# Output-projection weights staged in the last x chunk's buffer, with the closing expert tiles reordered on the tensor, scalar and vector engines

A Trainium2 kernel in raw Bass, reviewed for correctness before it was run.

## The reference

~~~python
import numpy as np
import jax
import jax.numpy as jnp
def _softmax(x, axis=-1):
    return jax.nn.softmax(x, axis=axis)
def _gelu(x):
    return jax.nn.gelu(x, approximate=True)
def _silu(x):
    return jax.nn.silu(x)
def _sigmoid(x):
    return jax.nn.sigmoid(x)
def _layernorm(x, axis=-1, eps=1e-05):
    m = jnp.mean(x, axis=axis, keepdims=True)
    v = jnp.var(x, axis=axis, keepdims=True)
    return (x - m) / jnp.sqrt(v + eps)
def _scatter_add(tgt, idx, src, axis=0):
    return tgt.at[idx].add(src)
def _segment_sum(src, seg, n):
    return jax.ops.segment_sum(src, seg, n)
kernel_name = 'mk_recurrent_d1_jaxref_r4_e008f3'
def setup_inputs(seed: int=0):
    np.random.seed(seed)
    _w = jnp.asarray
    def _L0_attn_setup():
        import jax, jax.numpy as jnp
        import numpy as np
        D_MODEL = 256
        N_STATE = 256
        def _ssm_scan(A, B_x):
            a = jnp.broadcast_to(A, B_x.shape)
            def combine(c1, c2):
                a1, b1 = c1
                a2, b2 = c2
                return (a1 * a2, a2 * b1 + b2)
            _, h = jax.lax.associative_scan(combine, (a, B_x), axis=1)
            return h
        key = jax.random.key(seed)
        k_x, k_A, k_Bw, k_Bb, k_Cw, k_Cb = jax.random.split(key, 6)
        x = jax.random.normal(k_x, (8, 512, D_MODEL), dtype=jnp.float32)
        log_A = jax.random.normal(k_A, (N_STATE,), dtype=jnp.float32) * 0.1 - 1.0
        bnd_B = 1.0 / np.sqrt(D_MODEL)
        B_w = jax.random.uniform(k_Bw, (N_STATE, D_MODEL), minval=-bnd_B, maxval=bnd_B, dtype=jnp.float32)
        B_b = jax.random.uniform(k_Bb, (N_STATE,), minval=-bnd_B, maxval=bnd_B, dtype=jnp.float32)
        bnd_C = 1.0 / np.sqrt(N_STATE)
        C_w = jax.random.uniform(k_Cw, (D_MODEL, N_STATE), minval=-bnd_C, maxval=bnd_C, dtype=jnp.float32)
        C_b = jax.random.uniform(k_Cb, (D_MODEL,), minval=-bnd_C, maxval=bnd_C, dtype=jnp.float32)
        return {'x': x, 'log_A': log_A, 'B_w': B_w, 'B_b': B_b, 'C_w': C_w, 'C_b': C_b}
    _L0_attn_in = _L0_attn_setup()
    def _L0_ffn_setup():
        import jax, jax.numpy as jnp
        import numpy as np
        B, S, H, I, E, TOP_K = (1, 512, 256, 512, 8, 2)
        key = jax.random.key(seed)
        ks = jax.random.split(key, 6)
        x = jax.random.normal(ks[0], (B, S, H), dtype=jnp.float32)
        Wr = jax.random.normal(ks[1], (H, E), dtype=jnp.float32) * (1.0 / np.sqrt(H))
        br = jnp.zeros((E,), dtype=jnp.float32)
        W1 = jax.random.normal(ks[2], (E, H, I), dtype=jnp.float32) * (1.0 / np.sqrt(H))
        W3 = jax.random.normal(ks[3], (E, H, I), dtype=jnp.float32) * (1.0 / np.sqrt(H))
        W2 = jax.random.normal(ks[4], (E, I, H), dtype=jnp.float32) * (1.0 / np.sqrt(I))
        return {'x': x, 'Wr': Wr, 'br': br, 'W1': W1, 'W3': W3, 'W2': W2}
    _L0_ffn_in = _L0_ffn_setup()
    _d = {'L0_attn_x': _L0_attn_in['x'], 'L0_attn_log_A': _L0_attn_in['log_A'], 'L0_attn_B_w': _L0_attn_in['B_w'], 'L0_attn_B_b': _L0_attn_in['B_b'], 'L0_attn_C_w': _L0_attn_in['C_w'], 'L0_attn_C_b': _L0_attn_in['C_b'], 'L0_ffn_Wr': _L0_ffn_in['Wr'], 'L0_ffn_br': _L0_ffn_in['br'], 'L0_ffn_W1': _L0_ffn_in['W1'], 'L0_ffn_W3': _L0_ffn_in['W3'], 'L0_ffn_W2': _L0_ffn_in['W2']}
    _x0 = _d['L0_attn_x']
    _d['L0_attn_x'] = jax.random.normal(jax.random.fold_in(jax.random.key(seed), 1), (8, 1024, 256), dtype=_x0.dtype)
    del _x0
    return _d
def reference(L0_attn_x, L0_attn_log_A, L0_attn_B_w, L0_attn_B_b, L0_attn_C_w, L0_attn_C_b, L0_ffn_Wr, L0_ffn_br, L0_ffn_W1, L0_ffn_W3, L0_ffn_W2):
    def _L0_attn_ref(x, log_A, B_w, B_b, C_w, C_b):
        import jax, jax.numpy as jnp
        import numpy as np
        D_MODEL = 256
        N_STATE = 256
        def _ssm_scan(A, B_x):
            a = jnp.broadcast_to(A, B_x.shape)
            def combine(c1, c2):
                a1, b1 = c1
                a2, b2 = c2
                return (a1 * a2, a2 * b1 + b2)
            _, h = jax.lax.associative_scan(combine, (a, B_x), axis=1)
            return h
        A = jax.nn.sigmoid(log_A)
        B_x = jnp.einsum('btd,nd->btn', x, B_w) + B_b
        h = _ssm_scan(A, B_x)
        y = jnp.einsum('btn,dn->btd', h, C_w) + C_b
        return y
    def _L0_ffn_ref(x, Wr, br, W1, W3, W2):
        import jax, jax.numpy as jnp
        import numpy as np
        B, S, H, I, E, TOP_K = (1, 512, 256, 512, 8, 2)
        logits = jnp.einsum('bsh,he->bse', x, Wr) + br
        routing_weights, expert_indices = jax.lax.top_k(logits, TOP_K)
        routing_weights = jax.nn.softmax(routing_weights, axis=-1)
        c = jnp.sum(jax.nn.one_hot(expert_indices, E, dtype=x.dtype) * routing_weights[..., None], axis=-2)
        gate = jnp.einsum('bsh,ehi->besi', x, W1)
        up = jnp.einsum('bsh,ehi->besi', x, W3)
        h = jax.nn.silu(gate) * up
        y = jnp.einsum('besi,eih->besh', h, W2)
        out = jnp.einsum('bse,besh->bsh', c, y)
        return out
    x = L0_attn_x
    xn = _layernorm(x, axis=-1)
    s = _L0_attn_ref(xn, L0_attn_log_A, L0_attn_B_w, L0_attn_B_b, L0_attn_C_w, L0_attn_C_b)
    g = _silu(_L0_ffn_ref(xn, L0_ffn_Wr, L0_ffn_br, L0_ffn_W1, L0_ffn_W3, L0_ffn_W2))
    x = x + s * g
    return x
_drawn_inputs = setup_inputs
def setup_inputs(seed=0):
    import zlib
    import numpy as np
    out = dict(_drawn_inputs(seed))
    spreads = {'L0_ffn_br': (0.0, 0.293)}
    factors = {'L0_attn_log_A': 64.0, 'L0_attn_B_b': 8.0, 'L0_attn_C_b': 6.491}
    for name, (base, spread) in spreads.items():
        noise = np.random.default_rng([zlib.crc32(name.encode()), seed]).standard_normal(out[name].shape)
        drawn = base * np.exp(spread * noise) if base else spread * noise
        out[name] = jnp.asarray(drawn.astype(out[name].dtype))
    for name, factor in factors.items():
        out[name] = (out[name] * factor).astype(out[name].dtype)
    return out
~~~

## The kernel before

This version passed the check below.

Parts that the change does not touch are left out, as marked.

~~~python
from contextlib import ExitStack, contextmanager
import concourse.bass as bass
from concourse import mybir
P = 128
BATCH, SEQ, D = 8, 1024, 256
E, I = 8, 512
N_STATE = 256
EPS = 1e-5
T = BATCH * SEQ
TILES = T // P
CT = 4
CHUNKS = TILES // CT
CW = CT * P
KD = D // P
ROW = D + 2
KI = I // P
KN = N_STATE // P
TW = 2 * P
PAIR_TILES = 2 * T // TW
ODD_TILES = E - 1
SLOT_TILES = 2 * PAIR_TILES + ODD_TILES + 1
GROUP = 8
assert PAIR_TILES == GROUP * (ODD_TILES + 1)
SWITCH_AT, COLUMN_AT, PAIR_EXPERT_AT, ODD_EXPERT_AT, SWITCHES_AT, PLAN = 0, PAIR_TILES, 136, 145, 153, 154
LOADED_AGAIN = range(4, 16)
PAIRS = 2 * TILES
W_COLS = 2 * KD * I + KI * D
W3_AT, W2_AT = KD * I, 2 * KD * I
W_PARTS = ((0, KD * I), (W3_AT, KD * I), (W2_AT, KI * D))
LO_AT = W2_AT
LN_GROUPS = ((0, 1), (1, 2)) + tuple((c, c + 2) for c in range(2, CHUNKS, 2))
LN_GROUP = [n for n, (a, b) in enumerate(LN_GROUPS) for c in range(a, b)]
SECOND_USE, FIRST_USE = CHUNKS - 2, 4
LOADS_FIRST = 8
DVE_TILES = [(0,) if c % 2 == 0 else () for c in range(CHUNKS - 2)] + [(0, 1), (0, 1, 2)]
POOL_TILES = [(1,) if c % 2 == 0 else (0, 1) for c in range(CHUNKS - 2)] + [(), (3,)]
ACT_TILES = [(2, 3)] * (CHUNKS - 1) + [()]
DVE_DONE, POOL_DONE, ACT_DONE = ([sum(1 for t in of[:c + 1] if t) for c in range(CHUNKS)] for of in (DVE_TILES, POOL_TILES, ACT_TILES))
Q = 32
LOWEST = -3.0e38
XG_RING, Y_RING, OH_RING = 4, 2, 3
LAST_PARTS = ((0, 2 * D, 5), (2 * D, D, 7), (3 * D, D, 0))
S_BANKS = ((0, 1), (2, 3), (4, 6), (5, 7))
HALVES = 2 * (CHUNKS - 1)
PARKED, PARKED_LOW = 8, 2
PARKED_IN = range(11, 14)
ON_DVE = range(19, HALVES, 2)
PLACED = 9
LAST_PREPARED = 24
ZERO_PARTS = 4
BX_ORDER = (0, 1, 2, 3, 6, 4, 5, *range(7, CHUNKS))
BX_EARLY, BX_BEFORE, BX_AFTER = 5, 10, 14
BX_BESIDE = (0, 1, 3, 5, 6, 7, 9, 11)
BX_KEPT_AT = (3, 4, 5, 7, 8, 9, 11, 13)
EARLY_BANKS = (5, 7)
BATCH_TILES = 4
BATCHES = TILES // BATCH_TILES
# ... lines 58 to 61 left out
def build(nc, x, log_A, B_w, B_b, C_w, C_b, Wr, br, W1, W3, W2, out):
    f32, f32r, bf16, i32 = mybir.dt.float32, mybir.dt.float32r, mybir.dt.bfloat16, mybir.dt.int32
    ALU, ACT, AX = mybir.AluOpType, mybir.ActivationFunctionType, mybir.AxisListType
    x_v = x.rearrange("b (j p) d -> p (b j) d", p=P)
    out_v = out.rearrange("b (j p) d -> p (b j) d", p=P)
    xn_rows = nc.dram_tensor("xn_rows", [T + TW, ROW], f32).ap()
    xn_v = xn_rows[0:T, 0:D].rearrange("(j p) d -> p j d", p=P)
    weights_v = xn_rows[0:T, D:ROW].rearrange("(j p) k -> p j k", p=P)
    y_rows = nc.dram_tensor("y_rows", [T + TW, D], f32).ap()
    y_v = y_rows[0:T, :].rearrange("(j p) d -> p j d", p=P)
    ctx = ExitStack()
    with ctx:
        def sb(name, shape, dt, where=ctx):
            return where.enter_context(nc.sbuf_tensor(name, shape, dt))
        def sem(name):
            return ctx.enter_context(nc.semaphore(name))
# ... lines 78 to 89 left out
        with ExitStack() as head:
            xnT = sb("xnT", [P, CHUNKS, KD, CW], f32, head)
            scratch = sb("scratch", [P, 2 * CT * D], f32, head)
            BwT = sb("BwT", [P, KD, N_STATE], f32, head)
            Wr_sb = sb("Wr_sb", [P, KD, E], f32, head)
            Wr_q = sb("Wr_q", [P, KD, Q], f32, head)
# ... lines 96 to 99 left out
            br_sb = sb("br_sb", [P, E], f32, head)
            eps_sb = sb("eps_sb", [P, 1], f32, head)
            zero_bf = sb("zero_bf", [P, 2 * SLOT_TILES], bf16, head)
        with ExitStack() as mid:
            raw = sb("raw", [P, W_COLS], f32, mid)
            W_sb = sb("W_sb", [P, 2 * W_COLS], f32r, mid)
            xg = sb("xg", [P, XG_RING, 2, ROW], f32, mid)
            hbuf = sb("hbuf", [P, KI * TW], f32, mid)
            parts = sb("parts", [P, 5360], f32r, mid)
            y_sb = sb("y_sb", [P, Y_RING, 2, D], f32, mid)
            y_low = sb("y_low", [P, 2, D], f32, mid)
            ident_r = sb("ident_r", [P, P], f32r, mid)
            w_slot = sb("w_slot", [P, SLOT_TILES], f32, mid)
        with ExitStack() as tail:
            Cb_all = sb("Cb_all", [P, D], f32, tail)
            Cw_raw = sb("Cw_raw", [P, KD, N_STATE], f32, tail)
            CwT = sb("CwT", [P, KN * D], f32, tail)
            parked = sb("parked", [P, PARKED_LOW * 2 * D], f32, tail)
            pad_to_weights = sb("pad_to_weights", [P, W_COLS - 2 * KN * D - D - PARKED_LOW * 2 * D], f32, tail)
            yy = sb("yy", [P, CHUNKS, CT * D], f32, tail)
        late_x.close()
        with ExitStack() as odd:
            odd_raw = sb("odd_raw", [P, W_COLS], f32, odd)
            odd_W = sb("odd_W", [P, 2 * W_COLS], f32r, odd)
            odd_xh = sb("odd_xh", [P, KD * P], f32r, odd)
            odd_xl = sb("odd_xl", [P, KD * P], f32r, odd)
            odd_h = sb("odd_h", [P, I], f32, odd)
            odd_hh = sb("odd_hh", [P, I], f32r, odd)
            odd_hl = sb("odd_hl", [P, I], f32r, odd)
            odd_y = sb("odd_y", [P, D], f32, odd)
            odd_y_low = sb("odd_y_low", [P, D], f32, odd)
            odd_xg = sb("odd_xg", [P, ROW], f32, odd)
        with ExitStack() as planning:
            odd_weights = sb("odd_weights", [P, 3 * W_COLS], f32, planning)
            plan_work = sb("plan_work", [P, 2 * KD * P + 3 * I], f32, planning)
        del pad_to_weights, odd_weights
        def x_of(c):
            first = LOADED_AGAIN[0]
            x_c, at = (x_kept, c) if c < first else (x_late, c - first)
            return x_c[:, at * CT:(at + 1) * CT, :]
        X_STEP, H_STEP = 288, 1040
# ... lines 141 to 182 left out
        ENDS = PAIRS + 4
# ... lines 184 to 209 left out
        EXT = PAIR_TILES + 4
# ... lines 211 to 217 left out
        bank = [ctx.enter_context(nc.psum_tensor(f"bank{n}", [P, 512], f32)) for n in range(8)]
# ... lines 219 to 251 left out
        ident_r_ready = sem("ident_r_ready")
        raw_loaded = [sem(f"raw_loaded{n}") for n in (1, 3, 2)]
        w_high = [sem(f"w_high{n}") for n in (1, 3, 2)]
        w_low = [sem(f"w_low{n}") for n in (1, 3, 2)]
        xg_loaded = [sem(f"xg_loaded{q}") for q in range(XG_RING)]
        xT_psum, xh_ready, xl_ready = sem("xT_psum"), sem("xh_ready"), sem("xl_ready")
        gate_psum, up_psum, silu_ready, h_ready = sem("gate_psum"), sem("up_psum"), sem("silu_ready"), sem("h_ready")
        hh_ready, hl_ready = sem("hh_ready"), sem("hl_ready")
        tile_done, y_low_ready, y_ready = sem("tile_done"), sem("y_low_ready"), sem("y_ready")
        slot_weighed, choice_ready = sem("slot_weighed"), sem("choice_ready")
        y_stored = [sem(f"y_stored{q}") for q in range(Y_RING)]
        scan_done = sem("scan_done")
        c_loaded, CwT_psum = sem("c_loaded"), sem("CwT_psum")
        CwT_ready = sem("CwT_ready")
        y_loaded = [sem(f"y_loaded{c}") for c in range(CHUNKS)]
        s_psum = sem("s_psum")
        g_ready, u_ready, out_ready = sem("g_ready"), sem("u_ready"), sem("out_ready")
        out_stored = sem("out_stored")
        Cb_all_loaded, biased = sem("Cb_all_loaded"), sem("biased")
        last_gated, last_added, x_added = sem("last_gated"), sem("last_added"), sem("x_added")
        def h_half(g0, q):
            return h_sb[:, bass.ds(g0 * SEQ, KN * SEQ)].rearrange("p (m s) -> p m s", m=KN)[:, :, q * CW:(q + 1) * CW]
        def wait_apart(eng, semaphore, value):
            eng.wait_ge(semaphore, value)
            eng.sem_inc(waits_passed, 1)
        def added_by_pool(halves):
            return sum(half not in ON_DVE for half in range(halves))
        def w_part(n, low, of=W_sb):
            at, cols = W_PARTS[n]
            if n == 2:
                return of[:, 2 * at:2 * (at + cols)].rearrange("p (k s d) -> p k s d", k=KI, s=2)[:, :, low, :]
            return of[:, low * LO_AT + at:low * LO_AT + at + cols]
        def raw_part(n, of=raw):
            at, cols = W_PARTS[n]
            return of[:, at:at + cols].rearrange("p (k d) -> p k d", k=KI) if n == 2 else of[:, at:at + cols]
        W_v = (W1.rearrange("e (k p) i -> p e k i", p=P), W3.rearrange("e (k p) i -> p e k i", p=P),
# ... lines 288 to 297 left out
        def _(eng):
            def load_x(c):
                eng.dma_start(x_of(c), x_v[:, c * CT:(c + 1) * CT, :]).then_inc(x_loaded[c], 16)
            def store_xn(c):
                wait_xn(eng, c)
                eng.dma_start(xn_v[:, c * CT:(c + 1) * CT, :], xn_of(c)).then_inc(xn_stored[c // 2], 16)
            for c in range(LOADS_FIRST):
                load_x(c)
            for c in range(CHUNKS):
                store_xn(c)
                if c + LOADS_FIRST < CHUNKS:
                    load_x(c + LOADS_FIRST)
            def zero_rows():
                eng.wait_ge(zeros_ready, 1)
                for n in range(ZERO_PARTS):
                    j = TILES // ZERO_PARTS
                    eng.dma_start(y_v[:, n * j:(n + 1) * j, :], zeros[:, 0:D].unsqueeze(1).broadcast_to([P, j, D])).then_inc(rows_zeroed, 16)
                for rows in (xn_rows, y_rows):
                    cols = rows.shape[1]
                    eng.dma_start(rows[T:T + TW, :].rearrange("(t p) d -> p t d", p=P),
                                  zeros[:, 0:cols].unsqueeze(1).broadcast_to([P, 2, cols])).then_inc(rows_zeroed, 16)
            zero_rows()
            eng.wait_ge(bx_psum, 2 * (BX_ORDER.index(2) + 1))
            for n in range(3):
                if n == 2:
                    eng.wait_ge(rows_zeroed, 16 * (ZERO_PARTS + 2))
                load_w(eng, n, 0).then_inc(raw_loaded[n], 16)
            eng.wait_ge(odd_stored, 16 * ODD_TILES)
            for c in LOADED_AGAIN:
                load_x(c)
            eng.wait_ge(tile_done, PAIR_TILES)
            for q in range(Y_RING):
                eng.wait_ge(y_stored[q], 32 * len(range(q, PAIR_TILES, Y_RING)))
            for c in range(CHUNKS):
                if c == PARKED_IN[0]:
                    eng.wait_ge(u_ready, PARKED)
                eng.dma_start(yy[:, c, :].rearrange("p (t d) -> p t d", t=CT), y_v[:, c * CT:(c + 1) * CT, :]).then_inc(y_loaded[c], 16)
            for c in range(CHUNKS - 1):
                eng.wait_ge(out_ready, added_by_pool(2 * c + 2))
                if 2 * c + 1 in ON_DVE:
                    eng.wait_ge(x_added, ON_DVE.index(2 * c + 1) + 1)
                eng.dma_start(out_v[:, c * CT:(c + 1) * CT, :], x_of(c)).then_inc(out_stored, 16)
            for n, (at, cols, b) in enumerate(LAST_PARTS):
                t, j = slice(at // D, (at + cols) // D), (CHUNKS - 1) * CT + at // D
                eng.wait_ge(last_added, n + 1)
                eng.dma_start(out_v[:, j:j + cols // D, :], x_of(CHUNKS - 1)[:, t, :]).then_inc(out_stored, 16)
            eng.wait_ge(out_stored, 16 * (CHUNKS - 1 + len(LAST_PARTS)))
        @block.gpsimd
        def _(eng):
            done = [0]
            def link(ins):
# ... lines 349 to 411 left out
            def switches_of(a, b):
# ... lines 413 to 415 left out
                link(eng.tensor_tensor(switched, switched, now, ALU.mult))
                eng.tensor_copy(plan[:, SWITCH_AT + a:SWITCH_AT + b], switched).then_inc(plan_ready, 1)
            first = XG_RING
            count(odds_until[:, 0:first], plan_no[:, 1:first + 1], odd_from)
# ... lines 420 to 508 left out
            def scatter(i):
                wait_apart(eng, y_ready, i + 1)
                if i % GROUP == 0 and i:
                    eng.wait_ge(odd_stored, 16 * (i // GROUP))
                elif i:
                    eng.wait_ge(y_stored[(i - 1) % Y_RING], 32 * ((i - 1) // Y_RING + 1))
# ... lines 515 to 559 left out
        def _(eng):
# ... lines 561 to 563 left out
            eng.dma_start(Bb_sb[:, :], B_b.rearrange("(m p) -> p m", p=P), allow_slow_non_contiguous=True).then_inc(small_loaded, 16)
            eng.dma_start(br_sb[:, :], br.rearrange("(a e) -> a e", a=1).broadcast_to([P, E])).then_inc(small_loaded, 16)
            def keep_xnT(c):
                eng.wait_ge(xnT_psum, c + 1)
# ... lines 568 to 570 left out
            def keep_logits(g):
                eng.wait_ge(router_done, g + 1)
                if g >= 2:
                    eng.wait_ge(logits_psum, g - 1)
                eng.activation(logitsT[:, g % 2 * CW:(g % 2 + 1) * CW], ps_logitsT[:, :], ACT.Copy).then_inc(logitsT_ready, 1)
            def take_root(n):
                a, b = LN_GROUPS[n]
# ... lines 578 to 593 left out
            eng.wait_ge(BwT_psum, 1)
            eng.activation(BwT[:, :, :], bank[5][:, :].rearrange("p (k n) -> p k n", k=KD), ACT.Copy).then_inc(BwT_ready, 1)
            eng.wait_ge(small_loaded, 64)
            eng.activation(Wr_q[:, :, 0:E], Wr_sb[:, :, :], ACT.Copy).then_inc(Wr_ready, 1)
            def keep_bx(pos, m):
                c = BX_ORDER[pos]
# ... lines 600 to 639 left out
            def high(n):
                eng.activation(w_part(n, 0), raw_part(n), ACT.Copy).then_inc(w_high[n], 1)
            def switch_at(i):
                if isinstance(i, int) and i == XG_RING:
                    eng.wait_ge(plan_ready, 6)
                return planned(eng, SWITCH_AT + i, E - 1)
            def load_next(n, switch):
                e = planned(eng, PAIR_EXPERT_AT + switch, E - 1)
                wait_apart(eng, w_low[n], switch)
                load_w(eng, n, e).then_inc(raw_loaded[n], 16)
            def high_if(switch, n):
                with eng.If(switch > 0):
                    eng.wait_ge(raw_loaded[n], switch * 16 + 16)
                    high(n)
                    for m in ((), (0, 1), (2,))[n]:
                        load_next(m, switch + 1)
            eng.wait_ge(xn_dve_ready, DVE_DONE[CHUNKS - 1])
            eng.wait_ge(xn_pool_ready, POOL_DONE[CHUNKS - 1])
            eng.activation(ident_r[:, :], ident[:, :], ACT.Copy).then_inc(ident_r_ready, 1)
            eng.wait_ge(table_psum, 1)
            for n in range(3):
                eng.wait_ge(raw_loaded[n], 16)
                high(n)
            eng.wait_ge(tables_ready, 1)
# ... lines 664 to 669 left out
            def x_high(i, to=xh):
                eng.wait_ge(xT_psum, i + 1)
                eng.activation(to, ps_xT[:, :].rearrange("p (k n) -> p k n", k=KD), ACT.Copy).then_inc(xh_ready, 1)
            def silu(i, n):
                if not isinstance(i, int) or i:
                    eng.wait_ge(hl_ready, 2 * i + (n - 1))
                eng.wait_ge(gate_psum, 2 * i + (n + 1))
                eng.activation(hbuf[:, n * 512:(n + 1) * 512], ps_gate[n][:, :], ACT.Silu).then_inc(silu_ready, 1)
            def h_high(i, r, n):
                eng.wait_ge(h_ready, 2 * i + (n + 1))
                eng.activation(hh[r][:, n * 512:(n + 1) * 512], hbuf[:, n * 512:(n + 1) * 512], ACT.Copy).then_inc(hh_ready, 1)
            def keep_y_low(i):
                eng.wait_ge(slot_weighed, i + 1)
                for t in range(2):
                    eng.activation(y_low[:, t, :], ps_y[t][:, D:2 * D], ACT.Identity, scale=w_slot[:, bass.ds(2 * i + t, 1)]).then_inc(y_low_ready, 1)
            def keep_C():
                eng.wait_ge(CwT_psum, 1)
                eng.activation(CwT[:, :], bank[6][:, :], ACT.Copy).then_inc(CwT_ready, 1)
            def odd_load(j):
                wait_apart(eng, odd_plan_ready, 1)
# ... lines 690 to 694 left out
            def odd_high(j, n):
                eng.wait_ge(odd_raw_loaded, 48 * j + 48)
                eng.activation(w_part(n, 0, odd_W), raw_part(n, odd_raw), ACT.Copy).then_inc(odd_w_high, 1)
            def odd_piece(n, j):
                if n == 4:
                    eng.wait_ge(odd_xT_psum, j + 1)
                    eng.activation(odd_xh[:, :], ps_odd[:, 0:KD * P], ACT.Copy).then_inc(odd_xh_ready, 1)
                elif n in (5, 6):
                    eng.wait_ge(odd_up_psum, 2 * j + (n - 4))
                    eng.activation(odd_h[:, (n - 5) * D:(n - 4) * D], ps_odd[:, 0:D], ACT.Silu).then_inc(odd_silu_ready, 1)
                elif n == 7:
                    eng.wait_ge(odd_hT_psum, j + 1)
                    eng.activation(odd_hh[:, :], ps_odd[:, :], ACT.Copy).then_inc(odd_hh_ready, 1)
            def odd_keep_y_low(j):
                eng.wait_ge(odd_weighed, j + 1)
                eng.wait_ge(odd_done, j + 1)
                eng.activation(odd_y_low[:, :], ps_odd[:, D:2 * D], ACT.Identity, scale=w_slot[:, 2 * PAIR_TILES:2 * PAIR_TILES + 1]).then_inc(odd_y_low_ready, 1)
            def expert_step(i, n, y=True, gate=True, xT=True, odd=None, odd_ended=None):
                r = n % 2
                if y:
# ... lines 715 to 717 left out
                if y:
                    eng.wait_ge(tile_done, i)
                    keep_y_low(i - 1)
                    high_if(switch, 2)
# ... lines 722 to 746 left out
            for n in range(2):
                high_if(switch, n)
            switch = switch_at(1)
            for half in range(2):
                silu(0, half)
            high_if(switch, 0)
            x_high(1)
            for half in range(2):
                h_high(0, 0, half)
            high_if(switch, 1)
            switch = switch_at(0)
            load_next(2, 1)
            high_if(switch, 2)
            for n in range(GROUP):
                expert_step(n, n, y=n > 0, odd=0)
            with loop(eng, 1, ODD_TILES, 1) as j:
                for n in range(GROUP):
                    expert_step(j * GROUP + n, n, odd=j, odd_ended=j - 1 if n == 0 else None)
            last = PAIR_TILES - 1
            for n in range(GROUP - 2):
                expert_step(last - 7 + n, n, odd_ended=ODD_TILES - 1 if n == 0 else None)
            switched = planned(eng, SWITCHES_AT, E - 1)
            for n in range(2):
                eng.wait_ge(raw_loaded[n], switched * 16 + 32)
            eng.dma_start(Cb_all[:, :], C_b.rearrange("(a n) -> a n", a=1).broadcast_to([P, D])).then_inc(Cb_all_loaded, 16)
            eng.dma_start(Cw_raw[:, :, :], C_w.rearrange("(k p) n -> p k n", p=P)).then_inc(c_loaded, 16)
            expert_step(last - 1, GROUP - 2, xT=False)
            keep_C()
            expert_step(last, GROUP - 1, gate=False, xT=False)
            eng.wait_ge(tile_done, PAIR_TILES)
            keep_y_low(last)
            wait_apart(eng, raw_loaded[2], switched * 16 + 32)
            for c in range(CHUNKS):
                eng.wait_ge(y_loaded[c], 16)
                eng.activation(yy[:, c, :], yy[:, c, :], ACT.Silu).then_inc(g_ready, 1)
        @block.vector
        def _(eng):
            done = [0]
            def link(ins, between=lambda: None):
                done[0] += 1
                ins.then_inc(dve_step, 1)
                between()
                eng.wait_ge(dve_step, done[0])
            def tiles(v):
                return v.rearrange("p (j e) -> p j e", e=E)
            def per_tile(v):
                return v.unsqueeze(2).broadcast_to([P, v.shape[1], E])
            def per_expert(v, n=TILES):
                return v.unsqueeze(1).broadcast_to([P, n, E])
            br_tiles = br_sb[:, :].unsqueeze(1).broadcast_to([P, CT * 4, E]).rearrange("p (c t) e -> p c t e", c=4)
            def take_logits(g):
                eng.wait_ge(logits_psum, g + 1)
# ... lines 799 to 948 left out
            def low(n):
                eng.tensor_tensor(w_part(n, 1), raw_part(n), w_part(n, 0).bitcast(f32), ALU.subtract).then_inc(w_low[n], 1)
            def switch_at(i):
                if isinstance(i, int) and i == XG_RING:
                    eng.wait_ge(plan_ready, 6)
                return planned(eng, SWITCH_AT + i, E - 1)
            def low_if(switch, n):
                with eng.If(switch > 0):
                    eng.wait_ge(w_high[n], switch + 1)
                    low(n)
            def weigh(at, rows, column):
# ... lines 960 to 989 left out
            def odd_add_y(j):
# ... lines 991 to 993 left out
                eng.scalar_tensor_tensor(out=odd_y[:, :], in0=ps_odd[:, 0:D], scalar=w_slot[:, odd_slot], in1=odd_y_low[:, :], op0=ALU.mult,
                                         op1=ALU.add).then_inc(odd_y_ready, 1)
            def mul_up(i, n):
                eng.wait_ge(silu_ready, 2 * i + (n + 1))
                eng.wait_ge(up_psum, 2 * i + (n + 1))
                half = hbuf[:, n * 512:(n + 1) * 512]
                eng.tensor_tensor(half, half, ps_up[n][:, :], ALU.mult).then_inc(h_ready, 1)
            def h_low(i, r, n):
                cols = slice(n * 512, (n + 1) * 512)
                eng.wait_ge(hh_ready, 2 * i + (n + 1))
                eng.tensor_tensor(hl[r][:, cols], hbuf[:, cols], hh[r][:, cols].bitcast(f32), ALU.subtract).then_inc(hl_ready, 1)
            def add_y(i, r, stored):
                for t in range(2):
                    eng.wait_ge(y_low_ready, 2 * i + (t + 1))
# ... lines 1008 to 1011 left out
                last.then_inc(y_ready, 1)
            def expert_step(i, n, stored=None, switched=True, w2=True, gate=True, xT=True, odd=None, odd_ended=None):
                r = n % 2
                if switched:
# ... lines 1016 to 1056 left out
            count(owner, plan_no[:, PAIR_TILES:EXT], pair_ends[:, 0:E - 1], owner_compared)
            eng.tensor_tensor_scan(odd_ends, plan_no[:, 1:2].broadcast_to([P, E]), odd_of, 0.0, ALU.mult, ALU.add).then_inc(counts_ready, 1)
            eng.wait_ge(w_high[2], 1)
            low(2)
# ... lines 1061 to 1070 left out
            def scan(i0, n):
                h_b = h_sb[:, bass.ds(i0 * (KN * SEQ // 4), KN * SEQ)]
                at = n * CW
                if n % 2:
                    eng.wait_ge(scan_done, i0 + n)
                eng.tensor_tensor_scan(h_b[:, at:at + CW], A_sb[:, n // 2:n // 2 + 1].broadcast_to([P, CW]),
                                       h_b[:, at:at + CW], h_b[:, at - 1:at] if n % 2 else 0.0,
                                       ALU.mult, ALU.add).then_inc(scan_done, 1)
            def in_ring(n):
                return (n - 1) // 2 * 32
            for n in range(GROUP):
                expert_step(n, n, stored=in_ring(n) or None, w2=n > 0, odd=0)
                scan(n // 4 * 4, n % 4)
            scan_groups = 4 * BATCH // GROUP
            with loop(eng, 1, scan_groups, 1) as j:
                for n in range(GROUP):
                    expert_step(j * GROUP + n, n, j * (16 * GROUP) + in_ring(n), odd=j, odd_ended=j - 1 if n == 0 else None)
                    scan(j * GROUP + n // 4 * 4, n % 4)
            with loop(eng, scan_groups, ODD_TILES, 1) as j:
                for n in range(GROUP):
                    expert_step(j * GROUP + n, n, j * (16 * GROUP) + in_ring(n), odd=j, odd_ended=j - 1 if n == 0 else None)
            last = PAIR_TILES - 1
            for n in range(GROUP - 2):
                i = last - 7 + n
                expert_step(i, n, 16 * (i - n) + in_ring(n), odd_ended=ODD_TILES - 1 if n == 0 else None)
            switched = planned(eng, SWITCHES_AT, E - 1)
            expert_step(last - 1, GROUP - 2, 16 * (last - 7) + in_ring(GROUP - 2), xT=False)
            expert_step(last, GROUP - 1, 16 * (last - 7) + in_ring(GROUP - 1), gate=False, xT=False)
            def place(half):
                return half // 2, half % 2 * 2 * D, S_BANKS[half // 2 % 4][half % 2]
            def biased_sum(half):
                b = place(half)[2]
                if half >= PARKED:
                    return bank[b][:, :]
                if half < PARKED_LOW:
                    return parked[:, half * 2 * D:(half + 1) * 2 * D]
                at = (half - PARKED_LOW) % 2 * 2 * D
                return yy[:, PARKED_IN[(half - PARKED_LOW) // 2], at:at + 2 * D]
            def add_bias(half):
                b = place(half)[2]
                eng.wait_ge(s_psum, half + 1)
                eng.tensor_tensor(biased_sum(half).rearrange("p (t d) -> p t d", d=D), bank[b][:, :].rearrange("p (t d) -> p t d", d=D),
                                  Cb_all[:, :].unsqueeze(1).broadcast_to([P, 2, D]), ALU.add).then_inc(biased, 1)
            def apply(half):
                c, at, _ = place(half)
                two = yy[:, c, at:at + 2 * D]
                eng.wait_ge(g_ready, c + 1)
                eng.wait_ge(biased, half + 1)
                eng.tensor_tensor(biased_sum(half) if half in ON_DVE else two, two, biased_sum(half), ALU.mult).then_inc(u_ready, 1)
            def add_x(half):
# ... lines 1121 to 1125 left out
            def last_rows(at, cols):
                return x_of(CHUNKS - 1).rearrange("p t d -> p (t d)")[:, at:at + cols]
            def prepare_last():
                eng.wait_ge(g_ready, CHUNKS)
                weighed = parked[:, 0:CT * D]
                link(eng.tensor_tensor(weighed.rearrange("p (t d) -> p t d", d=D), yy[:, CHUNKS - 1, :].rearrange("p (t d) -> p t d", d=D),
                                       Cb_all[:, :].unsqueeze(1).broadcast_to([P, CT, D]), ALU.mult))
                eng.wait_ge(x_loaded[CHUNKS - 1], 32)
                link(eng.tensor_tensor(last_rows(0, CT * D), weighed, last_rows(0, CT * D), ALU.add))
            def apply_last(n):
                at, cols, b = LAST_PARTS[n]
                part = yy[:, CHUNKS - 1, at:at + cols]
                eng.wait_ge(s_psum, HALVES + n + 1)
                eng.tensor_tensor(part, part, bank[b][:, 0:cols], ALU.mult).then_inc(last_gated, 1)
            def add_last(n):
                at, cols, _ = LAST_PARTS[n]
                eng.wait_ge(last_gated, n + 1)
                eng.tensor_tensor(last_rows(at, cols), yy[:, CHUNKS - 1, at:at + cols], last_rows(at, cols), ALU.add).then_inc(last_added, 1)
            for n in (1, 2):
                wait_apart(eng, raw_loaded[n], switched * 16 + 32)
            eng.wait_ge(Cb_all_loaded, 16)
            for half in range(2):
                add_bias(half)
            add_y(last, 1, 16 * (last - 7) + in_ring(GROUP))
            for half in range(2, PLACED):
                add_bias(half)
            ahead = PLACED
            for half in range(HALVES - 1):
                apply(half)
                if half == LAST_PREPARED:
                    prepare_last()
                if ahead < HALVES and (half % 2 and half > 1 or ahead <= half + 2):
                    add_bias(ahead)
                    ahead += 1
                if half in ON_DVE:
                    add_x(half)
# ... lines 1162 to 1164 left out
            add_x(HALVES - 1)
            for n in range(1, len(LAST_PARTS)):
                apply_last(n)
                add_last(n)
        @block.tensor
        def _(eng):
# ... lines 1171 to 1271 left out
            for pos in range(BX_BEFORE, BX_AFTER):
# ... lines 1273 to 1278 left out
                make_bx(pos, between=some_batches)
            eng.matmul(ps_val[:, 0:2 * SLOT_TILES], zero_bf[:, 0:P], zero_bf[:, :], start=False, stop=True).then_inc(table_psum, 1)
            for pos in range(BX_AFTER, CHUNKS - 1):
                make_bx(pos)
# ... lines 1283 to 1290 left out
            def product(o, w_at, done, high_x=xh, low_x=xl):
                for m in range(KI):
# ... lines 1293 to 1300 left out
                    if m % 2:
                        last.then_inc(done, 1)
            def gate(i):
                eng.wait_ge(silu_ready, 2 * i)
                eng.wait_ge(xl_ready, i + 1)
                product(ps_gate, 0, gate_psum)
            def up(i):
                eng.wait_ge(h_ready, 2 * i)
                eng.wait_ge(hl_ready, 2 * i)
                product(ps_up, W3_AT, up_psum)
            def down(i, r, first=False):
                eng.wait_ge(hl_ready, 2 * i + 2)
                if first:
# ... lines 1314 to 1316 left out
                for t in range(2):
                    for k in range(KI):
# ... lines 1319 to 1321 left out
                        last = eng.matmul(ps_y[t][:, 0:D], h_l, W_sb[:, at:at + D], start=False, stop=k == KI - 1)
                last.then_inc(tile_done, 1)
            def odd_transpose_x(j):
                eng.wait_ge(odd_xg_loaded, 16 * j + 16)
# ... lines 1326 to 1351 left out
            def odd_down(j):
                eng.wait_ge(odd_hl_ready, j + 1)
                eng.wait_ge(odd_w_low, 3 * j + 3)
                for k in range(KI):
                    at = 2 * (W2_AT + k * D)
                    eng.matmul(ps_odd[:, :], odd_hh[:, k * P:(k + 1) * P], odd_W[:, at:at + 2 * D], start=k == 0, stop=False)
                    last = eng.matmul(ps_odd[:, 0:D], odd_hl[:, k * P:(k + 1) * P], odd_W[:, at:at + D], start=False, stop=k == KI - 1)
                last.then_inc(odd_done, 1)
            def odd_piece(n, j):
                if n == 3:
                    odd_transpose_x(j)
                elif n in (4, 5):
                    odd_gate_up(j, n - 4)
                elif n == 6:
                    odd_transpose_h(j)
                elif n == 7:
                    odd_down(j)
            def transpose_C():
                eng.wait_ge(c_loaded, 16)
                eng.wait_ge(odd_y_ready, ODD_TILES)
                for m in range(KN):
                    for k in range(KD):
                        last = eng.transpose(bank[6][:, m * D + k * P:m * D + (k + 1) * P], Cw_raw[:, k, m * P:(m + 1) * P], ident[:, :])
                last.then_inc(CwT_psum, 1)
            eng.wait_ge(ident_r_ready, 1)
            transpose_x(0, 32)
            bx_half(CHUNKS - 1, 1)
            eng.wait_ge(bx_ready, 2 * CHUNKS - 2)
            eng.wait_ge(xl_ready, 1)
            product(ps_gate, 0, gate_psum, first_xh, first_xl)
            transpose_x(1, 32)
            eng.wait_ge(bx_ready, 2 * CHUNKS)
            product(ps_up, W3_AT, up_psum, first_xh, first_xl)
            def step(j, n, first=False):
                i = j * GROUP + n
                gate(i + 1)
                up(i + 1)
                transpose_x((n + 2) % XG_RING, j * (GROUP // XG_RING * 32) + ((n + 2) // XG_RING * 32 + 32))
                down(i, n % 2, first=first)
            for n in range(GROUP):
                step(0, n, first=n == 0)
                odd_piece(n, 0)
            with loop(eng, 1, ODD_TILES, 1) as j:
                for n in range(GROUP):
                    step(j, n)
                    odd_piece(n, j)
            last = PAIR_TILES - 1
            for n in range(GROUP - 2):
                step(ODD_TILES, n)
            gate(last)
            up(last)
            transpose_C()
            down(last - 1, 0)
            def states_out(c):
                h_g = h_half(c // 2 * 2, c % 2)
                for n, (at, cols, b) in enumerate(LAST_PARTS if c == CHUNKS - 1 else ((0, 2 * D, S_BANKS[c % 4][0]), (2 * D, 2 * D, S_BANKS[c % 4][1]))):
                    reused = 2 * (CHUNKS - len(S_BANKS)) if n == 2 else 2 * (c - len(S_BANKS)) + n
                    if reused in ON_DVE:
                        eng.wait_ge(x_added, ON_DVE.index(reused) + 1)
                    elif reused >= PARKED:
                        eng.wait_ge(u_ready, reused + 1)
                    elif reused >= 0:
                        eng.wait_ge(biased, reused + 1)
                    for t in range(at // D, (at + cols) // D):
                        o = bank[b][:, t * D - at:(t + 1) * D - at]
                        for m in range(KN):
                            last = eng.matmul(o, h_g[:, m, t * P:(t + 1) * P], CwT[:, m * D:(m + 1) * D],
                                              start=m == 0, stop=m == KN - 1)
                    last.then_inc(s_psum, 1)
            eng.wait_ge(scan_done, 4 * BATCH)
            eng.wait_ge(CwT_ready, 1)
            eng.wait_ge(silu_ready, 2 * PAIR_TILES)
            states_out(0)
            down(last, 1)
            for c in range(1, CHUNKS):
                if c == 3:
                    eng.wait_ge(y_ready, PAIR_TILES)
                states_out(c)
_INS = ["L0_attn_x", "L0_attn_log_A", "L0_attn_B_w", "L0_attn_B_b", "L0_attn_C_w", "L0_attn_C_b",
        "L0_ffn_Wr", "L0_ffn_br", "L0_ffn_W1", "L0_ffn_W3", "L0_ffn_W2"]
def kernel(**inputs):
    import numpy as np
    import concourse.bacc as bacc
    from concourse.bass_utils import run_bass_kernel_spmd
    nc = bacc.Bacc("TRN2", target_bir_lowering=False, num_devices=1)
    arrays, args = {}, []
    for name in _INS:
        a = np.ascontiguousarray(inputs[name])
        arrays[name] = a
        args.append(nc.dram_tensor(name, a.shape, mybir.dt.from_np(a.dtype), kind="ExternalInput").ap())
    out = nc.dram_tensor("out", [BATCH, SEQ, D], mybir.dt.float32, kind="ExternalOutput").ap()
# ... lines 1443 to 1445 left out
~~~

## The change

The change loads `C_w` and `C_b` early from the sync queue, as soon as the odd tiles are stored. It parks them in the SBUF of x chunk 15, whose reload is held back until both have been consumed. With the load out of the scalar engine's way, the last two expert steps are written out by hand. `down(last - 1)` and the transpose of C now run before `up(last)`, and the first state product is split around `down(last)`, so that the engines wait less on each other in the tail.

~~~diff
--- before.py
+++ after.py
@@ -111,12 +111,11 @@
             ident_r = sb("ident_r", [P, P], f32r, mid)
             w_slot = sb("w_slot", [P, SLOT_TILES], f32, mid)
         with ExitStack() as tail:
             Cb_all = sb("Cb_all", [P, D], f32, tail)
-            Cw_raw = sb("Cw_raw", [P, KD, N_STATE], f32, tail)
             CwT = sb("CwT", [P, KN * D], f32, tail)
             parked = sb("parked", [P, PARKED_LOW * 2 * D], f32, tail)
-            pad_to_weights = sb("pad_to_weights", [P, W_COLS - 2 * KN * D - D - PARKED_LOW * 2 * D], f32, tail)
+            pad_to_weights = sb("pad_to_weights", [P, W_COLS - KN * D - D - PARKED_LOW * 2 * D], f32, tail)
             yy = sb("yy", [P, CHUNKS, CT * D], f32, tail)
         late_x.close()
         with ExitStack() as odd:
             odd_raw = sb("odd_raw", [P, W_COLS], f32, odd)
@@ -266,10 +265,13 @@
         y_loaded = [sem(f"y_loaded{c}") for c in range(CHUNKS)]
         s_psum = sem("s_psum")
         g_ready, u_ready, out_ready = sem("g_ready"), sem("u_ready"), sem("out_ready")
         out_stored = sem("out_stored")
-        Cb_all_loaded, biased = sem("Cb_all_loaded"), sem("biased")
+        Cb_all_ready, biased = sem("Cb_all_ready"), sem("biased")
         last_gated, last_added, x_added = sem("last_gated"), sem("last_added"), sem("x_added")
+        late_rows = x_of(CHUNKS - 1).rearrange("p t d -> p (t d)")
+        Cw_raw = late_rows[:, 0:KD * N_STATE].rearrange("p (k n) -> p k n", k=KD)
+        Cb_raw = late_rows[:, KD * N_STATE:KD * N_STATE + D]
         def h_half(g0, q):
             return h_sb[:, bass.ds(g0 * SEQ, KN * SEQ)].rearrange("p (m s) -> p m s", m=KN)[:, :, q * CW:(q + 1) * CW]
         def wait_apart(eng, semaphore, value):
             eng.wait_ge(semaphore, value)
@@ -322,15 +324,20 @@
                 if n == 2:
                     eng.wait_ge(rows_zeroed, 16 * (ZERO_PARTS + 2))
                 load_w(eng, n, 0).then_inc(raw_loaded[n], 16)
             eng.wait_ge(odd_stored, 16 * ODD_TILES)
-            for c in LOADED_AGAIN:
+            eng.dma_start(Cw_raw, C_w.rearrange("(k p) n -> p k n", p=P)).then_inc(c_loaded, 16)
+            eng.dma_start(Cb_raw, C_b.rearrange("(a n) -> a n", a=1).broadcast_to([P, D])).then_inc(c_loaded, 16)
+            for c in LOADED_AGAIN[:-1]:
                 load_x(c)
             eng.wait_ge(tile_done, PAIR_TILES)
             for q in range(Y_RING):
                 eng.wait_ge(y_stored[q], 32 * len(range(q, PAIR_TILES, Y_RING)))
             for c in range(CHUNKS):
                 if c == PARKED_IN[0]:
+                    eng.wait_ge(CwT_ready, 1)
+                    eng.wait_ge(Cb_all_ready, 1)
+                    load_x(CHUNKS - 1)
                     eng.wait_ge(u_ready, PARKED)
                 eng.dma_start(yy[:, c, :].rearrange("p (t d) -> p t d", t=CT), y_v[:, c * CT:(c + 1) * CT, :]).then_inc(y_loaded[c], 16)
             for c in range(CHUNKS - 1):
                 eng.wait_ge(out_ready, added_by_pool(2 * c + 2))
@@ -765,15 +772,25 @@
             last = PAIR_TILES - 1
             for n in range(GROUP - 2):
                 expert_step(last - 7 + n, n, odd_ended=ODD_TILES - 1 if n == 0 else None)
             switched = planned(eng, SWITCHES_AT, E - 1)
+            switch = switch_at(last - 1)
+            eng.wait_ge(tile_done, last - 1)
+            keep_y_low(last - 2)
+            high_if(switch, 2)
+            switch = switch_at(last)
+            for half in range(2):
+                silu(last, half)
             for n in range(2):
-                eng.wait_ge(raw_loaded[n], switched * 16 + 32)
-            eng.dma_start(Cb_all[:, :], C_b.rearrange("(a n) -> a n", a=1).broadcast_to([P, D])).then_inc(Cb_all_loaded, 16)
-            eng.dma_start(Cw_raw[:, :, :], C_w.rearrange("(k p) n -> p k n", p=P)).then_inc(c_loaded, 16)
-            expert_step(last - 1, GROUP - 2, xT=False)
+                wait_apart(eng, raw_loaded[n], switched * 16 + 32)
             keep_C()
-            expert_step(last, GROUP - 1, gate=False, xT=False)
+            eng.wait_ge(tile_done, last)
+            keep_y_low(last - 1)
+            high_if(switch, 2)
+            for half in range(2):
+                h_high(last, 1, half)
+            eng.wait_ge(c_loaded, 32)
+            eng.activation(Cb_all[:, :], Cb_raw, ACT.Copy).then_inc(Cb_all_ready, 1)
             eng.wait_ge(tile_done, PAIR_TILES)
             keep_y_low(last)
             wait_apart(eng, raw_loaded[2], switched * 16 + 32)
             for c in range(CHUNKS):
@@ -1093,10 +1110,17 @@
             for n in range(GROUP - 2):
                 i = last - 7 + n
                 expert_step(i, n, 16 * (i - n) + in_ring(n), odd_ended=ODD_TILES - 1 if n == 0 else None)
             switched = planned(eng, SWITCHES_AT, E - 1)
-            expert_step(last - 1, GROUP - 2, 16 * (last - 7) + in_ring(GROUP - 2), xT=False)
-            expert_step(last, GROUP - 1, 16 * (last - 7) + in_ring(GROUP - 1), gate=False, xT=False)
+            low_if(switch_at(last - 1), 2)
+            add_y(last - 2, 1, 16 * (last - 7) + in_ring(GROUP - 2))
+            switch = switch_at(last)
+            add_y(last - 1, 0, 16 * (last - 7) + in_ring(GROUP - 1))
+            low_if(switch, 2)
+            for half in range(2):
+                mul_up(last, half)
+            for half in range(2):
+                h_low(last, 1, half)
             def place(half):
                 return half // 2, half % 2 * 2 * D, S_BANKS[half // 2 % 4][half % 2]
             def biased_sum(half):
                 b = place(half)[2]
@@ -1142,9 +1166,9 @@
                 eng.wait_ge(last_gated, n + 1)
                 eng.tensor_tensor(last_rows(at, cols), yy[:, CHUNKS - 1, at:at + cols], last_rows(at, cols), ALU.add).then_inc(last_added, 1)
             for n in (1, 2):
                 wait_apart(eng, raw_loaded[n], switched * 16 + 32)
-            eng.wait_ge(Cb_all_loaded, 16)
+            eng.wait_ge(Cb_all_ready, 1)
             for half in range(2):
                 add_bias(half)
             add_y(last, 1, 16 * (last - 7) + in_ring(GROUP))
             for half in range(2, PLACED):
@@ -1366,9 +1390,9 @@
                     odd_transpose_h(j)
                 elif n == 7:
                     odd_down(j)
             def transpose_C():
-                eng.wait_ge(c_loaded, 16)
+                eng.wait_ge(c_loaded, 32)
                 eng.wait_ge(odd_y_ready, ODD_TILES)
                 for m in range(KN):
                     for k in range(KD):
                         last = eng.transpose(bank[6][:, m * D + k * P:m * D + (k + 1) * P], Cw_raw[:, k, m * P:(m + 1) * P], ident[:, :])
@@ -1398,14 +1422,16 @@
             last = PAIR_TILES - 1
             for n in range(GROUP - 2):
                 step(ODD_TILES, n)
             gate(last)
+            down(last - 1, 0)
+            transpose_C()
             up(last)
-            transpose_C()
-            down(last - 1, 0)
-            def states_out(c):
+            def states_out(c, parts=slice(None)):
                 h_g = h_half(c // 2 * 2, c % 2)
                 for n, (at, cols, b) in enumerate(LAST_PARTS if c == CHUNKS - 1 else ((0, 2 * D, S_BANKS[c % 4][0]), (2 * D, 2 * D, S_BANKS[c % 4][1]))):
+                    if n not in range(len(LAST_PARTS))[parts]:
+                        continue
                     reused = 2 * (CHUNKS - len(S_BANKS)) if n == 2 else 2 * (c - len(S_BANKS)) + n
                     if reused in ON_DVE:
                         eng.wait_ge(x_added, ON_DVE.index(reused) + 1)
                     elif reused >= PARKED:
@@ -1420,10 +1446,11 @@
                     last.then_inc(s_psum, 1)
             eng.wait_ge(scan_done, 4 * BATCH)
             eng.wait_ge(CwT_ready, 1)
             eng.wait_ge(silu_ready, 2 * PAIR_TILES)
-            states_out(0)
+            states_out(0, slice(0, 1))
             down(last, 1)
+            states_out(0, slice(1, 2))
             for c in range(1, CHUNKS):
                 if c == 3:
                     eng.wait_ge(y_ready, PAIR_TILES)
                 states_out(c)
~~~

## The check

The check is the build for the chip, then a run in the instruction-level simulator with its race detector on. The run must end, and the outputs must be finite and agree with the reference within bounds. The ways it can end:

A. it passes
B. a data race: two accesses to the same memory (SBUF, PSUM or DRAM) that nothing orders, a PSUM bank conflict among them
C. a semaphore race: a wait that different increments can meet, or an increment or clear that is not ordered with a wait and can change what the wait sees
D. deadlock or hang: instructions wait on each other for ever, whether the build finds the cycle, the simulator stops, or the run times out
E. NaN or inf turns up in an output or on the way
F. wrong values: finite, but they differ from the reference by more than the check allows
G. a read of memory that was never written or still holds another tile's data, or an access out of bounds
H. the build refuses the kernel: no space, an operand or instruction that the hardware rules do not allow, or a check of the builder such as low-precision accumulation
I. the chip stops the program with an error

## The review, before the run

**Staging in x chunk 15.** `Cw_raw` and `Cb_raw` are columns 0–511 and 512–767 of `x_of(15)`, which is offset 11264 in the late x buffer. From the visible sizes, `odd_y`, `odd_y_low` and `odd_xg` lie there (11264, 11520, 11776).
- The sync engine writes after `eng.wait_ge(odd_stored, 16 * ODD_TILES)`. The last odd store follows the add that reads `odd_y_low`, and that follows `odd_weighed` and `odd_done`. The old reload of chunk 15 used the same wait.
- The reload must follow both readers. The PE transposes lead to `CwT_psum`, then `CwT_ready`; the ACT copy leads to `Cb_all_ready`. The sync engine waits for both before `load_x(CHUNKS - 1)`.
- `prepare_last` still waits for `x_loaded[15]` at 32. It runs at half 24; the reload is issued before the chunk-11 load of `yy`. There is no cycle.

**`c_loaded`.** Two DMAs give 32, and both waiters ask for 32, so no partial count is trusted.

**Tail layout over `raw`.** 256 + 512 + 1024 + 1280 = 3072 = `W_COLS`, so `yy` still starts at `W_sb`.
- `parked` moves from columns 1280–2303 to 768–1791, so it now touches the W1 part. The vector engine still waits only for `raw_loaded` 1 and 2.
- This is closed transitively. ACT does `wait_apart(eng, raw_loaded[n], ...)` for n = 0 and 1 before the copy that raises `Cb_all_ready`, and the vector engine waits for that before `add_bias(0)`.
- `CwT` and `Cb_all` lie wholly in W1, and ACT writes them after the same waits.

**Order of the last tiles (last = 63).**
- PE: gate(63), down(62), transpose_C, up(63), state part 0, down(63), state part 1.
- ACT: y_low(61), W2 high for 62, silu(63), keep_C, y_low(62), W2 high for 63, h_high(63), Cb copy, y_low(63).
- DVE: W2 low for 62, add_y(61), add_y(62), W2 low for 63, mul_up(63), h_low(63), add_bias(0) and (1), add_y(63).
- keep_C needs down(62), which needs add_y(61), which needs y_low(61), already issued. `load_next` inside `high_if(switch, 2)` blocks on DVE's low, which sits behind add_y(62); its y_low(62) precedes the block. `add_bias(1)` needs down(63), which needs h_low(63), earlier on DVE. No circle.

**W2 visibility.** On DVE, low for 63 now follows add_y(62). down(63) waits `hl_ready` 128, whose increments come after that low. For tile 62, low still precedes add_y(61). This relies on a `y_ready` wait in the hidden part of `down`, which single-buffered `ps_y` needs anyway.

**Ring counts.** add_y(61), (62), (63) pass 960, 992, 992, equal to 32·(i//2). Parities 1, 0, 1 match, and `hh[1]`/`hl[1]` match `down(last, 1)`.

**PSUM.** Bank 6 is rewritten after `odd_y_ready` 7, and chunk 2 reuses it after `CwT_ready`. Banks 0 and 1 are free at `silu_ready` 128. Chunk 1 comes after down(63), hence after mul_up(63). Chunk 3 still waits `y_ready` 64.

**`s_psum` split.** `range(3)[slice(0, 1)]` and `[slice(1, 2)]` give one increment each, in the old order; the default covers all three parts of chunk 15.

**Buffers in flight.** silu(63) waits for `hl_ready` 125/126 before writing `hbuf`. y_low(62) follows down(62). Halves 2–7 go into `yy` only after state chunk 1, hence after down(63) has read `parts`.

**Numerics.** The ACT copy of `C_b` is fp32 to fp32. All shapes match.

**Least trust.** The hand-written replacement of `expert_step`, whose body is partly hidden. If `weigh` for tile 62 or 63 had lived outside the `xT` branch, `slot_weighed` would fall short and ACT would hang. It most likely goes with the x rows two tiles ahead, which `xT=False` already skipped in both replaced calls.

Chances: A 81, B 6, C 2, D 6, E 1, F 2, G 1, H 1, I 0.
Forecast: A.

## The result

The version passed the check.

## An earlier try

An earlier version of this change failed with a data race:

~~~text
RaceCondition: Single-core race (core 0)
WRITE(yy) without proper synchronization with prior op READ(y_sb) that updates y_stored1 to 96, but this WRITE only waited on y_stored1 >= 64. Both are SDMA packets (numbered per (queue, engine) ring, over the whole run, in the order their producers registered them): prior is packets on SWDGE queue 0 (qPoolDynamic) engines 0,1,2,3,4,5,6,7,8,9,10,11,12,13,14,15 (#33 on engine 0); current is packets on HWDGE queue of Activation (qActDynamicHW) engines 0,1,2,3,4,5,6,7,8,9,10,11,12,13,14,15 (#14 on engine 0): different DMA queues, and nothing but a waited semaphore orders packets across queues. Re [cut]
Prior Instruction I-810 :  PL DMACopy out=[dt.float32@y_rows_set:[[256, 8448], [1, 256]]] in=[dt.float32@y_sb_set+768:[[1024, 128], [1, 256]], dt.int32@token_at_set+11:[[136, 128], [1, 1]], R[Pool_val_8447_808]] queue=qPoolDynamic mode=Copy oob_is_err=True cce_op=AluOpType.add single_packet=False ant_dge_precooked=False  update:S[y_stored1]+=16
[cut]
~~~

From that version to this one:

~~~diff
--- before.py
+++ after.py
@@ -126,20 +126,18 @@
             odd_hh = sb("odd_hh", [P, I], f32r, odd)
             odd_hl = sb("odd_hl", [P, I], f32r, odd)
             odd_y = sb("odd_y", [P, D], f32, odd)
             odd_y_low = sb("odd_y_low", [P, D], f32, odd)
             odd_xg = sb("odd_xg", [P, ROW], f32, odd)
         with ExitStack() as planning:
             odd_weights = sb("odd_weights", [P, 3 * W_COLS], f32, planning)
             plan_work = sb("plan_work", [P, 2 * KD * P + 3 * I], f32, planning)
         del pad_to_weights, odd_weights
-        Cw_raw = yy[:, CHUNKS - 1, 0:KD * N_STATE].rearrange("p (k n) -> p k n", k=KD)
-        Cb_raw = yy[:, CHUNKS - 1, KD * N_STATE:KD * N_STATE + D]
         def x_of(c):
             first = LOADED_AGAIN[0]
             x_c, at = (x_kept, c) if c < first else (x_late, c - first)
             return x_c[:, at * CT:(at + 1) * CT, :]
         X_STEP, H_STEP = 288, 1040
         def x_part(at):
             return parts[:, at:at + KD * X_STEP].rearrange("p (k n) -> p k n", k=KD)[:, :, 0:TW]
         def h_part(at):
             return [parts[:, at + r * H_STEP:at + r * H_STEP + KI * TW] for r in range(2)]
@@ -264,18 +262,21 @@
         scan_done = sem("scan_done")
         c_loaded, CwT_psum = sem("c_loaded"), sem("CwT_psum")
         CwT_ready = sem("CwT_ready")
         y_loaded = [sem(f"y_loaded{c}") for c in range(CHUNKS)]
         s_psum = sem("s_psum")
         g_ready, u_ready, out_ready = sem("g_ready"), sem("u_ready"), sem("out_ready")
         out_stored = sem("out_stored")
         Cb_all_ready, biased = sem("Cb_all_ready"), sem("biased")
         last_gated, last_added, x_added = sem("last_gated"), sem("last_added"), sem("x_added")
+        late_rows = x_of(CHUNKS - 1).rearrange("p t d -> p (t d)")
+        Cw_raw = late_rows[:, 0:KD * N_STATE].rearrange("p (k n) -> p k n", k=KD)
+        Cb_raw = late_rows[:, KD * N_STATE:KD * N_STATE + D]
         def h_half(g0, q):
             return h_sb[:, bass.ds(g0 * SEQ, KN * SEQ)].rearrange("p (m s) -> p m s", m=KN)[:, :, q * CW:(q + 1) * CW]
         def wait_apart(eng, semaphore, value):
             eng.wait_ge(semaphore, value)
             eng.sem_inc(waits_passed, 1)
         def added_by_pool(halves):
             return sum(half not in ON_DVE for half in range(halves))
         def w_part(n, low, of=W_sb):
             at, cols = W_PARTS[n]
@@ -318,25 +319,30 @@
                     eng.dma_start(rows[T:T + TW, :].rearrange("(t p) d -> p t d", p=P),
                                   zeros[:, 0:cols].unsqueeze(1).broadcast_to([P, 2, cols])).then_inc(rows_zeroed, 16)
             zero_rows()
             eng.wait_ge(bx_psum, 2 * (BX_ORDER.index(2) + 1))
             for n in range(3):
                 if n == 2:
                     eng.wait_ge(rows_zeroed, 16 * (ZERO_PARTS + 2))
                 load_w(eng, n, 0).then_inc(raw_loaded[n], 16)
             eng.wait_ge(odd_stored, 16 * ODD_TILES)
-            for c in LOADED_AGAIN:
+            eng.dma_start(Cw_raw, C_w.rearrange("(k p) n -> p k n", p=P)).then_inc(c_loaded, 16)
+            eng.dma_start(Cb_raw, C_b.rearrange("(a n) -> a n", a=1).broadcast_to([P, D])).then_inc(c_loaded, 16)
+            for c in LOADED_AGAIN[:-1]:
                 load_x(c)
             eng.wait_ge(tile_done, PAIR_TILES)
             for q in range(Y_RING):
                 eng.wait_ge(y_stored[q], 32 * len(range(q, PAIR_TILES, Y_RING)))
             for c in range(CHUNKS):
                 if c == PARKED_IN[0]:
+                    eng.wait_ge(CwT_ready, 1)
+                    eng.wait_ge(Cb_all_ready, 1)
+                    load_x(CHUNKS - 1)
                     eng.wait_ge(u_ready, PARKED)
                 eng.dma_start(yy[:, c, :].rearrange("p (t d) -> p t d", t=CT), y_v[:, c * CT:(c + 1) * CT, :]).then_inc(y_loaded[c], 16)
             for c in range(CHUNKS - 1):
                 eng.wait_ge(out_ready, added_by_pool(2 * c + 2))
                 if 2 * c + 1 in ON_DVE:
                     eng.wait_ge(x_added, ON_DVE.index(2 * c + 1) + 1)
                 eng.dma_start(out_v[:, c * CT:(c + 1) * CT, :], x_of(c)).then_inc(out_stored, 16)
             for n, (at, cols, b) in enumerate(LAST_PARTS):
                 t, j = slice(at // D, (at + cols) // D), (CHUNKS - 1) * CT + at // D
@@ -754,36 +760,34 @@
             x_high(1)
             for half in range(2):
                 h_high(0, 0, half)
             high_if(switch, 1)
             switch = switch_at(0)
             load_next(2, 1)
             high_if(switch, 2)
             for n in range(GROUP):
                 expert_step(n, n, y=n > 0, odd=0)
-            eng.dma_start(Cw_raw, C_w.rearrange("(k p) n -> p k n", p=P)).then_inc(c_loaded, 16)
-            eng.dma_start(Cb_raw, C_b.rearrange("(a n) -> a n", a=1).broadcast_to([P, D])).then_inc(c_loaded, 16)
             with loop(eng, 1, ODD_TILES, 1) as j:
                 for n in range(GROUP):
                     expert_step(j * GROUP + n, n, odd=j, odd_ended=j - 1 if n == 0 else None)
             last = PAIR_TILES - 1
             for n in range(GROUP - 2):
                 expert_step(last - 7 + n, n, odd_ended=ODD_TILES - 1 if n == 0 else None)
             switched = planned(eng, SWITCHES_AT, E - 1)
-            for n in range(2):
-                eng.wait_ge(raw_loaded[n], switched * 16 + 32)
             switch = switch_at(last - 1)
             eng.wait_ge(tile_done, last - 1)
             keep_y_low(last - 2)
             high_if(switch, 2)
             switch = switch_at(last)
             for half in range(2):
                 silu(last, half)
+            for n in range(2):
+                wait_apart(eng, raw_loaded[n], switched * 16 + 32)
             keep_C()
             eng.wait_ge(tile_done, last)
             keep_y_low(last - 1)
             high_if(switch, 2)
             for half in range(2):
                 h_high(last, 1, half)
             eng.wait_ge(c_loaded, 32)
             eng.activation(Cb_all[:, :], Cb_raw, ACT.Copy).then_inc(Cb_all_ready, 1)
             eng.wait_ge(tile_done, PAIR_TILES)
~~~

## Why

The riskiest choice is where `Cw_raw` and `Cb_raw` live while other data still moves. The earlier try decides this point.

**The earlier place.** It staged them in `yy[:, CHUNKS - 1, ...]` and loaded them from the scalar queue after the first eight tiles. Counting the `mid` buffers in code order gives `y_sb` at columns 17664–18687 and `y_low` at 18688–19199. Chunk 15 of `yy` starts at 3072 + 15·1024 = 18432. `Cw_raw` therefore covered the last 256 columns of `y_sb` and half of `y_low`; `Cb_raw` covered the other half.

The race report agrees: the prior read is at `y_sb_set+768`, which is ring slot 1, second half. Its `token_at_set+11` fits tile 5, and tiles 1, 3 and 5 bring `y_stored1` to 96. The writer was ordered only behind 64. Waiting for 96 there would not have been enough, because later tiles still use both buffers. The data needed another place or a later load.

**The place that passed.** `x_of(CHUNKS - 1)` is columns 11264–12287 of the late x buffer. If `odd` starts at the same address (the lines are left out), `Cw_raw` covers `odd_y` and `odd_y_low`, and `Cb_raw` lies inside `odd_xg`. `eng.wait_ge(odd_stored, 16 * ODD_TILES)` precedes both loads, and the seventh odd store is itself the last read of `odd_y` and follows the last use of the other two. `plan_work` ends at 11264.

**The reload.** `LOADED_AGAIN[:-1]` leaves chunk 15 out of the early loads. `load_x(CHUNKS - 1)` comes after the waits on `CwT_ready` and `Cb_all_ready`. Keeping the full `LOADED_AGAIN` would have put a second write on the same bytes with nothing between them (not run). The two explicit waits look implied as well: full `y_stored` needs `keep_y_low(last)`, which follows both copies on the scalar engine.

**`c_loaded`.** Two loads share it, and both readers wait for the total, 32. Keeping 16 in `transpose_C` would have let completions of both loads fill the count (not run).

**The tail layout.** With `Cw_raw` gone, 256 + 512 + 1024 + 1280 = 3072, so `yy` still starts at `W_sb`. The old subtraction in `pad_to_weights` would have moved `yy` 512 columns into the W2 part of `raw` (not run). `parked` now begins at 768, inside W1. The vector engine waits only for parts 1 and 2 itself. Part 0 is covered because the scalar engine waits for it before raising `Cb_all_ready`.

**Order in the tail.** The tensor engine runs `gate(last)`, `down(last - 1, 0)`, `transpose_C()`, `up(last)`. The scalar engine runs `silu(last, half)`, `keep_C()`, then waits for `tile_done` at `last`. Each wait points at something earlier on the other engine. Leaving `down(last - 1, 0)` after `up(last)` while `mul_up(last, half)` still followed `add_y(last - 1, ...)` would not have closed a circle: `up(last)` waits only for counts of earlier tiles, so `gate` and `up` would run and `add_y` would be later, not blocked. That order would cost time rather than hang, as far as the visible lines show (not run).

**The split product.** `add_bias(1)` needs `s_psum` 2, which follows `down(last, 1)`. That needs `hl_ready` 128, raised by `h_low(last, 1, half)` earlier on the vector engine. `states_out(0, ...)` still raises `s_psum` once per half.

**Not settled.** The repair changed the place, the queue, the time of the load and the `raw_loaded` waits together. Which of these were needed separately was not run. The report as printed shows one conflict. The bodies of `expert_step`, `down` and `weigh` are partly left out.

## On a chip

The pass does not show timing on a chip, nor that every overlap there is covered. The Trainium skill's page "DMA: Bandwidth & Descriptors" says that two DMAs on one queue are not ordered against each other and that only the full count means all data has landed; the code meets this for the staged loads by waiting for 32. No chip run is shown.

## The review in hindsight

The forecast was right. The deciding step was the first one: placing `Cw_raw` and `Cb_raw` at 11264, matching them to `odd_y`, `odd_y_low` and `odd_xg`, and closing the write with `odd_stored` and the reload with `CwT_ready` and `Cb_all_ready`. The earlier try failed on exactly this question, the lifetime of the bytes under the staging area. The review also saw that `parked` had moved into W1 and found the transitive order through the scalar engine.

One small gap: it credits the two new waits with ordering the reload and does not say that the `y_stored` waits before them appear to order it already. The result does not turn on it.

## What to carry to other kernels

When a staging buffer is laid over other storage, add up the columns of every buffer below it and find the last use of each, not just the next one. A race report names one pair and one missing count; before raising the wait, check whether the same bytes are used again later, in which case those later uses must be ordered after the readers of the loaded data, or the place or the time of the load must change. If two DMAs that can be in flight together share a semaphore, a reader of either must wait for their total.
